# Third small table on the one-hot path, with retuned start-up schedule, chunk staging and load semaphores

A Trainium2 kernel in raw Bass, reviewed for correctness before it was run.

## The reference

~~~python
import numpy as np
import jax
import jax.numpy as jnp
def _softmax(x, axis=-1):
    return jax.nn.softmax(x, axis=axis)
def _gelu(x):
    return jax.nn.gelu(x, approximate=True)
def _silu(x):
    return jax.nn.silu(x)
def _sigmoid(x):
    return jax.nn.sigmoid(x)
def _layernorm(x, axis=-1, eps=1e-05):
    m = jnp.mean(x, axis=axis, keepdims=True)
    v = jnp.var(x, axis=axis, keepdims=True)
    return (x - m) / jnp.sqrt(v + eps)
def _scatter_add(tgt, idx, src, axis=0):
    return tgt.at[idx].add(src)
def _segment_sum(src, seg, n):
    return jax.ops.segment_sum(src, seg, n)
kernel_name = 'mk_dlrm_tower_d1_rec_r8_cdc325'
def setup_inputs(seed: int=0):
    np.random.seed(seed)
    _w = jnp.asarray
    def _rec_inputs():
        import jax
        import jax.numpy as jnp
        _tk = jax.random.key(seed)
        dense_ctx = jax.random.normal(jax.random.fold_in(_tk, 190), (512, 16), jnp.float32)
        ids = jnp.stack([jax.random.randint(jax.random.fold_in(_tk, 200 + f), (512,), 0, v, jnp.int32) for f, v in enumerate([1000, 125000, 1250, 1250, 1250, 125000, 1000, 125000, 1000, 12500, 12500, 1250, 1000, 1250, 1250, 1250, 12500, 12500, 1250, 1250, 1000, 12500, 1250, 1000, 1250, 1250, 1000, 1000, 1000, 1250, 1250, 12500, 1000, 12500, 1000, 1250, 1250, 1250, 1000, 1250])], axis=1)
        tbl_0 = 0.05 * jax.random.normal(jax.random.fold_in(_tk, 500 + 0), (1000, 64), jnp.float32)
        tbl_1 = 0.05 * jax.random.normal(jax.random.fold_in(_tk, 500 + 1), (125000, 64), jnp.float32)
        tbl_2 = 0.05 * jax.random.normal(jax.random.fold_in(_tk, 500 + 2), (1250, 64), jnp.float32)
        tbl_3 = 0.05 * jax.random.normal(jax.random.fold_in(_tk, 500 + 3), (1250, 64), jnp.float32)
        tbl_4 = 0.05 * jax.random.normal(jax.random.fold_in(_tk, 500 + 4), (1250, 64), jnp.float32)
        tbl_5 = 0.05 * jax.random.normal(jax.random.fold_in(_tk, 500 + 5), (125000, 64), jnp.float32)
        tbl_6 = 0.05 * jax.random.normal(jax.random.fold_in(_tk, 500 + 6), (1000, 64), jnp.float32)
        tbl_7 = 0.05 * jax.random.normal(jax.random.fold_in(_tk, 500 + 7), (125000, 64), jnp.float32)
        tbl_8 = 0.05 * jax.random.normal(jax.random.fold_in(_tk, 500 + 8), (1000, 64), jnp.float32)
        tbl_9 = 0.05 * jax.random.normal(jax.random.fold_in(_tk, 500 + 9), (12500, 64), jnp.float32)
        tbl_10 = 0.05 * jax.random.normal(jax.random.fold_in(_tk, 500 + 10), (12500, 64), jnp.float32)
        tbl_11 = 0.05 * jax.random.normal(jax.random.fold_in(_tk, 500 + 11), (1250, 64), jnp.float32)
        tbl_12 = 0.05 * jax.random.normal(jax.random.fold_in(_tk, 500 + 12), (1000, 64), jnp.float32)
        tbl_13 = 0.05 * jax.random.normal(jax.random.fold_in(_tk, 500 + 13), (1250, 64), jnp.float32)
        tbl_14 = 0.05 * jax.random.normal(jax.random.fold_in(_tk, 500 + 14), (1250, 64), jnp.float32)
        tbl_15 = 0.05 * jax.random.normal(jax.random.fold_in(_tk, 500 + 15), (1250, 64), jnp.float32)
        tbl_16 = 0.05 * jax.random.normal(jax.random.fold_in(_tk, 500 + 16), (12500, 64), jnp.float32)
        tbl_17 = 0.05 * jax.random.normal(jax.random.fold_in(_tk, 500 + 17), (12500, 64), jnp.float32)
        tbl_18 = 0.05 * jax.random.normal(jax.random.fold_in(_tk, 500 + 18), (1250, 64), jnp.float32)
        tbl_19 = 0.05 * jax.random.normal(jax.random.fold_in(_tk, 500 + 19), (1250, 64), jnp.float32)
        tbl_20 = 0.05 * jax.random.normal(jax.random.fold_in(_tk, 500 + 20), (1000, 64), jnp.float32)
        tbl_21 = 0.05 * jax.random.normal(jax.random.fold_in(_tk, 500 + 21), (12500, 64), jnp.float32)
        tbl_22 = 0.05 * jax.random.normal(jax.random.fold_in(_tk, 500 + 22), (1250, 64), jnp.float32)
        tbl_23 = 0.05 * jax.random.normal(jax.random.fold_in(_tk, 500 + 23), (1000, 64), jnp.float32)
        tbl_24 = 0.05 * jax.random.normal(jax.random.fold_in(_tk, 500 + 24), (1250, 64), jnp.float32)
        tbl_25 = 0.05 * jax.random.normal(jax.random.fold_in(_tk, 500 + 25), (1250, 64), jnp.float32)
        tbl_26 = 0.05 * jax.random.normal(jax.random.fold_in(_tk, 500 + 26), (1000, 64), jnp.float32)
        tbl_27 = 0.05 * jax.random.normal(jax.random.fold_in(_tk, 500 + 27), (1000, 64), jnp.float32)
        tbl_28 = 0.05 * jax.random.normal(jax.random.fold_in(_tk, 500 + 28), (1000, 64), jnp.float32)
        tbl_29 = 0.05 * jax.random.normal(jax.random.fold_in(_tk, 500 + 29), (1250, 64), jnp.float32)
        tbl_30 = 0.05 * jax.random.normal(jax.random.fold_in(_tk, 500 + 30), (1250, 64), jnp.float32)
        tbl_31 = 0.05 * jax.random.normal(jax.random.fold_in(_tk, 500 + 31), (12500, 64), jnp.float32)
        tbl_32 = 0.05 * jax.random.normal(jax.random.fold_in(_tk, 500 + 32), (1000, 64), jnp.float32)
        tbl_33 = 0.05 * jax.random.normal(jax.random.fold_in(_tk, 500 + 33), (12500, 64), jnp.float32)
        tbl_34 = 0.05 * jax.random.normal(jax.random.fold_in(_tk, 500 + 34), (1000, 64), jnp.float32)
        tbl_35 = 0.05 * jax.random.normal(jax.random.fold_in(_tk, 500 + 35), (1250, 64), jnp.float32)
        tbl_36 = 0.05 * jax.random.normal(jax.random.fold_in(_tk, 500 + 36), (1250, 64), jnp.float32)
        tbl_37 = 0.05 * jax.random.normal(jax.random.fold_in(_tk, 500 + 37), (1250, 64), jnp.float32)
        tbl_38 = 0.05 * jax.random.normal(jax.random.fold_in(_tk, 500 + 38), (1000, 64), jnp.float32)
        tbl_39 = 0.05 * jax.random.normal(jax.random.fold_in(_tk, 500 + 39), (1250, 64), jnp.float32)
        _rk = jax.random.fold_in(_tk, 7)
        W_top1 = 0.0354441 * jax.random.normal(jax.random.fold_in(_tk, 801), (796, 512), jnp.float32)
        W_top2 = 0.0441942 * jax.random.normal(jax.random.fold_in(_tk, 802), (512, 256), jnp.float32)
        W_top3 = 0.0625 * jax.random.normal(jax.random.fold_in(_tk, 803), (256, 1), jnp.float32)
        b_top1 = jnp.zeros((512,), jnp.float32)
        b_top2 = jnp.zeros((256,), jnp.float32)
        return (dense_ctx, ids, tbl_0, tbl_1, tbl_2, tbl_3, tbl_4, tbl_5, tbl_6, tbl_7, tbl_8, tbl_9, tbl_10, tbl_11, tbl_12, tbl_13, tbl_14, tbl_15, tbl_16, tbl_17, tbl_18, tbl_19, tbl_20, tbl_21, tbl_22, tbl_23, tbl_24, tbl_25, tbl_26, tbl_27, tbl_28, tbl_29, tbl_30, tbl_31, tbl_32, tbl_33, tbl_34, tbl_35, tbl_36, tbl_37, tbl_38, tbl_39, W_top1, b_top1, W_top2, b_top2, W_top3)
    dense_ctx, ids, tbl_0, tbl_1, tbl_2, tbl_3, tbl_4, tbl_5, tbl_6, tbl_7, tbl_8, tbl_9, tbl_10, tbl_11, tbl_12, tbl_13, tbl_14, tbl_15, tbl_16, tbl_17, tbl_18, tbl_19, tbl_20, tbl_21, tbl_22, tbl_23, tbl_24, tbl_25, tbl_26, tbl_27, tbl_28, tbl_29, tbl_30, tbl_31, tbl_32, tbl_33, tbl_34, tbl_35, tbl_36, tbl_37, tbl_38, tbl_39, W_top1, b_top1, W_top2, b_top2, W_top3 = _rec_inputs()
    def _L0_rec_setup():
        import jax, jax.numpy as jnp
        import numpy as np
        B, N, E = (1024, 40, 64)
        P = N * (N - 1) // 2
        def _pair_indices(n):
            row, col = ([], [])
            for i in range(n - 1):
                for j in range(i + 1, n):
                    row.append(i)
                    col.append(j)
            return (np.asarray(row), np.asarray(col))
        key = jax.random.key(seed)
        k1, k2 = jax.random.split(key)
        inputs = jax.random.normal(k1, (B, N, E), dtype=jnp.float32)
        std = float(np.sqrt(2.0 / (E + E)))
        param = jax.random.normal(k2, (E, P, E), dtype=jnp.float32) * std
        return {'inputs': inputs, 'param': param}
    _L0_rec_all = _L0_rec_setup()
    _L0_rec_in = {k: v for k, v in _L0_rec_all.items() if k in ('param',)}
    del _L0_rec_all
    return {'dense_ctx': dense_ctx, 'ids': ids, 'tbl_0': tbl_0, 'tbl_1': tbl_1, 'tbl_2': tbl_2, 'tbl_3': tbl_3, 'tbl_4': tbl_4, 'tbl_5': tbl_5, 'tbl_6': tbl_6, 'tbl_7': tbl_7, 'tbl_8': tbl_8, 'tbl_9': tbl_9, 'tbl_10': tbl_10, 'tbl_11': tbl_11, 'tbl_12': tbl_12, 'tbl_13': tbl_13, 'tbl_14': tbl_14, 'tbl_15': tbl_15, 'tbl_16': tbl_16, 'tbl_17': tbl_17, 'tbl_18': tbl_18, 'tbl_19': tbl_19, 'tbl_20': tbl_20, 'tbl_21': tbl_21, 'tbl_22': tbl_22, 'tbl_23': tbl_23, 'tbl_24': tbl_24, 'tbl_25': tbl_25, 'tbl_26': tbl_26, 'tbl_27': tbl_27, 'tbl_28': tbl_28, 'tbl_29': tbl_29, 'tbl_30': tbl_30, 'tbl_31': tbl_31, 'tbl_32': tbl_32, 'tbl_33': tbl_33, 'tbl_34': tbl_34, 'tbl_35': tbl_35, 'tbl_36': tbl_36, 'tbl_37': tbl_37, 'tbl_38': tbl_38, 'tbl_39': tbl_39, 'W_top1': W_top1, 'b_top1': b_top1, 'W_top2': W_top2, 'b_top2': b_top2, 'W_top3': W_top3, 'L0_rec_param': _L0_rec_in['param']}
def reference(dense_ctx, ids, tbl_0, tbl_1, tbl_2, tbl_3, tbl_4, tbl_5, tbl_6, tbl_7, tbl_8, tbl_9, tbl_10, tbl_11, tbl_12, tbl_13, tbl_14, tbl_15, tbl_16, tbl_17, tbl_18, tbl_19, tbl_20, tbl_21, tbl_22, tbl_23, tbl_24, tbl_25, tbl_26, tbl_27, tbl_28, tbl_29, tbl_30, tbl_31, tbl_32, tbl_33, tbl_34, tbl_35, tbl_36, tbl_37, tbl_38, tbl_39, W_top1, b_top1, W_top2, b_top2, W_top3, L0_rec_param):
    import jax
    import jax.numpy as jnp
    def _L0_rec_ref(inputs, param):
        import jax, jax.numpy as jnp
        import numpy as np
        B, N, E = (1024, 40, 64)
        P = N * (N - 1) // 2
        def _pair_indices(n):
            row, col = ([], [])
            for i in range(n - 1):
                for j in range(i + 1, n):
                    row.append(i)
                    col.append(j)
            return (np.asarray(row), np.asarray(col))
        n = inputs.shape[1]
        rowidx, colidx = _pair_indices(n)
        p = inputs[:, rowidx]
        q = inputs[:, colidx]
        out = jnp.einsum('bie,fie,bif->bi', p, param, q)
        return out[:, None, :]
    e = jnp.stack([tbl_0[ids[:, 0]], tbl_1[ids[:, 1]], tbl_2[ids[:, 2]], tbl_3[ids[:, 3]], tbl_4[ids[:, 4]], tbl_5[ids[:, 5]], tbl_6[ids[:, 6]], tbl_7[ids[:, 7]], tbl_8[ids[:, 8]], tbl_9[ids[:, 9]], tbl_10[ids[:, 10]], tbl_11[ids[:, 11]], tbl_12[ids[:, 12]], tbl_13[ids[:, 13]], tbl_14[ids[:, 14]], tbl_15[ids[:, 15]], tbl_16[ids[:, 16]], tbl_17[ids[:, 17]], tbl_18[ids[:, 18]], tbl_19[ids[:, 19]], tbl_20[ids[:, 20]], tbl_21[ids[:, 21]], tbl_22[ids[:, 22]], tbl_23[ids[:, 23]], tbl_24[ids[:, 24]], tbl_25[ids[:, 25]], tbl_26[ids[:, 26]], tbl_27[ids[:, 27]], tbl_28[ids[:, 28]], tbl_29[ids[:, 29]], tbl_30[ids[:, 30]], tbl_31[ids[:, 31]], tbl_32[ids[:, 32]], tbl_33[ids[:, 33]], tbl_34[ids[:, 34]], tbl_35[ids[:, 35]], tbl_36[ids[:, 36]], tbl_37[ids[:, 37]], tbl_38[ids[:, 38]], tbl_39[ids[:, 39]]], axis=1)
    z = _L0_rec_ref(e, L0_rec_param)
    z = z.reshape(z.shape[0], -1)
    h = jnp.concatenate([z, dense_ctx], axis=1)
    h = jnp.maximum(h @ W_top1 + b_top1, 0.0)
    h = jnp.maximum(h @ W_top2 + b_top2, 0.0)
    y = h @ W_top3
    return y
_drawn_inputs = setup_inputs
def setup_inputs(seed=0):
    import zlib
    import numpy as np
    out = dict(_drawn_inputs(seed))
    spreads = {'b_top1': (0.0, 0.1), 'b_top2': (0.0, 0.1)}
    factors = {}
    for name, (base, spread) in spreads.items():
        noise = np.random.default_rng([zlib.crc32(name.encode()), seed]).standard_normal(out[name].shape)
        drawn = base * np.exp(spread * noise) if base else spread * noise
        out[name] = jnp.asarray(drawn.astype(out[name].dtype))
    for name, factor in factors.items():
        out[name] = (out[name] * factor).astype(out[name].dtype)
    return out
~~~

## The kernel before

This version passed the check below.

~~~python
import numpy as np
import concourse.bass as bass
from concourse import mybir
BATCH, FIELDS, EMB, DENSE = 512, 40, 64, 16
H1, H2 = 512, 256
P = 128
BT = BATCH // P
PAIRS = FIELDS * (FIELDS - 1) // 2
SMALL = (0, 6)
VOCAB = 1000
VT = 8
VR = VOCAB // VT
ORDER = [*SMALL, *(f for f in range(FIELDS) if f not in SMALL)]
def is_small(k):
    return ORDER[k] in SMALL
def smalls(k):
    return sum(is_small(x) for x in range(k + 1))
def gathers(k):
    return k + 1 - smalls(k)
TILES = []
for _k in range(1, FIELDS):
    _ms = list(range((_k + 1) // 2))
    TILES += [(_k, m) for m in (_ms if _k % 2 else _ms[::-1])]
NT = len(TILES)
FIRST_TILE = {k: min(t for t, x in enumerate(TILES) if x[0] == k) for k in range(1, FIELDS)}
LAST_TILE = {k: max(t for t, x in enumerate(TILES) if x[0] == k) for k in range(1, FIELDS)}
SLOTS = NT // 2
QUADS = NT // 4
CHUNK = 16
CHUNKS = NT // CHUNK
ZT = 64
ZB = -(-NT // ZT)
W1_CHUNKS = -(-ZB // 2)
ALL_CHUNKS = CHUNKS + W1_CHUNKS
Z_WINDOWS = ZT // 4
DENSE_ROW = 2 * ((NT % ZT) // 4)
SMALL_AT = [k for k in range(FIELDS) if is_small(k)]
GATHERED_AT = [k for k in range(FIELDS) if not is_small(k)]
def pair_index(i, j):
    return i * (2 * FIELDS - i - 1) // 2 + j - i - 1
def z_row(t, half):
    return P * (t // ZT) + 32 * (t % 4) + 2 * ((t % ZT) // 4) + half
def place_in_slot(t):
    a, b = TILES[t - t % 2][1], TILES[t - t % 2 + 1][1]
    return t % 2 if a <= b else 1 - t % 2
Z_BANK, E_BANKS = 6, (7, 4)
EARLY_SLOTS, EARLY_FIELDS = 12, 9
def slot_bank(s):
    return 2 * (s % 2) if s < EARLY_SLOTS else 2 * (s % 3)
def field_bank(k):
    return E_BANKS[k % 2] if k < EARLY_FIELDS else E_BANKS[0]
def last_with(bank_of, n, bank):
    return max((x for x in range(n) if bank_of(x) == bank), default=None)
RAW_RING, HI_RING, LO_RING, STACK_RING = 3, 2, 2, 5
G_RING, D_RING, K_RING, PROD_RING = 6, 3, 4, 6
SINGLE_QUADS = 20
COUPLES = 22
AHEAD = 3
LO_ON_VECTOR = 6
FIRST_CHUNKS = {0: 0, 1: 2, 2: 4, 3: 7}
DOUBLED_AHEAD, LO_LATER = 1, 2
ONEHOT_AHEAD = 1
def lead(k):
    return 1 if k < 6 else 3 if k < COUPLES else 9
def coupled(k):
    return k >= COUPLES
def arrivals(k):
    return sum(not is_small(x) for x in range(k % G_RING, k + 1, G_RING))
def schedule():
    steps, later = [], []
    def add(step, *followers):
        steps.append(step)
        if step[0] in "MT":
            for x in later:
                x[0] -= 1
            while any(x[0] <= 0 for x in later):
                x = next(x for x in later if x[0] <= 0)
                later.remove(x)
                steps.append(x[1])
        later.extend([n, x] for n, x in followers)
    def chunk(c, gap):
        lo_part = [(LO_LATER, ("L", c))] if c < LO_ON_VECTOR else []
        halves = [(gap, ("H", 2 * c)), (2 * gap, ("H", 2 * c + 1))] if c < CHUNKS else []
        add(("W", c), *lo_part, *halves)
    k = quads = 0
    for s in range(SLOTS):
        while k < FIELDS and (k < 2 or 2 * s + 1 >= FIRST_TILE[k] - lead(k)):
            if coupled(k) and any(x[1][0] == "P" for x in later):
                break
            for x in range(len(SMALL)):
                if max(x - ONEHOT_AHEAD, 0) == k:
                    add(("O", x))
            for c, before in FIRST_CHUNKS.items():
                if before == k:
                    chunk(c, 1)
            for x in range(FIELDS):
                if not is_small(x) and not coupled(x) and max(x - DOUBLED_AHEAD, 0) == k:
                    add(("D", x))
            add(("T", k), (1, ("P", k)))
            k += 2 if coupled(k) else 1
        if s and 2 * s % CHUNK == 0:
            chunk(2 * s // CHUNK + AHEAD, 1)
        add(("M", s))
        while quads < QUADS and s >= (2 * quads + 3 if quads < SINGLE_QUADS else 2 * quads + 5):
            for _ in range(1 if quads < SINGLE_QUADS else 2):
                steps.append(("S", quads))
                quads += 1
    return steps + [("W", c) for c in range(CHUNKS + AHEAD, ALL_CHUNKS)] + [("S", q) for q in range(quads, QUADS)]
def pool_order():
    order, c = [], LO_ON_VECTOR
    for k in range(FIELDS):
        if not is_small(k):
            order.append(("gather", k))
        while c < CHUNKS and k >= TILES[CHUNK * (c - AHEAD)][0] + 3:
            order.append(("lo", c))
            c += 1
    return order + [("lo", x) for x in range(c, ALL_CHUNKS)]
def build(nc, tables, ids, ids_row, row_no, chunks, ident, sel, dense_sel, dense, b1, w2, b2, w3, out):
    f32, f32r, i32 = mybir.dt.float32, mybir.dt.float32r, mybir.dt.int32
    ALU = mybir.AluOpType
    ACT = mybir.ActivationFunctionType
    STEPS = schedule()
    from contextlib import ExitStack
    ctx = ExitStack()
    with ctx:
        def sb(name, shape, dt=f32):
            return ctx.enter_context(nc.sbuf_tensor(name, shape, dt))
        def sem(name):
            return ctx.enter_context(nc.semaphore(name))
        row_no_sb = sb("row_no_sb", [P, VT])
        ids_sb = sb("ids_sb", [P, BT, FIELDS], i32)
        ident_sb = sb("ident_sb", [P, P])
        sel_sb = sb("sel_sb", [P, 62])
        dsel_sb = sb("dsel_sb", [DENSE, 32])
        dense_sb = sb("dense_sb", [DENSE, BATCH])
        gathered = sb("gathered", [P, G_RING // 2, BT, 2, EMB])
        twice = sb("twice", [P, D_RING, BT, 2, EMB])
        e_pairs = sb("e_pairs", [P, FIELDS // 2, BATCH])
        e_hi = sb("e_hi", [P, K_RING, BATCH], f32r)
        e_lo = sb("e_lo", [P, K_RING, BATCH], f32r)
        raw = sb("raw", [P, RAW_RING, CHUNK // 2 * P])
        hi = sb("hi", [P, HI_RING, CHUNK // 2 * P], f32r)
        lo = sb("lo", [P, LO_RING, CHUNK // 2 * P], f32r)
        stack = sb("stack", [P, STACK_RING, 2, CHUNK // 2 * P], f32r)
        prod = sb("prod", [P, PROD_RING, 2, BATCH])
        table_parts = [sb(f"table_parts{i}", [VR, VT, 2 * EMB], f32r) for i in range(2)]
        z_parts = sb("z_parts", [P, 2 * ZB, BATCH], f32r)
        z_hi, z_lo = z_parts[:, 0:ZB, :], z_parts[:, ZB:2 * ZB, :]
        w2_sb = sb("w2_sb", [P, H1 // P, H2])
        w3_sb = sb("w3_sb", [P, H2 // P, 1])
        b1_sb = sb("b1_sb", [P, H1 // P])
        b2_sb = sb("b2_sb", [P, H2 // P])
        h1_sb, h2_sb, y_sb = e_pairs[:, 0:4, :], e_pairs[:, 4:6, :], e_pairs[:, 6, 0:BT]
        onehot = z_parts[0:VR, :, :]
        ids_all = [e_pairs[0:VR, 16 + i, :].bitcast(i32) for i in range(2)]
        table_raw = [e_pairs[0:VR, 18 + i, :].rearrange("p (c x) -> p c x", x=EMB) for i in range(2)]
        psum = ctx.enter_context(nc.psum_tensor("psum", [P, 8, BATCH], f32))
        MLP_LOADS = 6
        ids_in, row_no_in, const_in, mlp_in = sem("ids_in"), sem("row_no_in"), sem("const_in"), sem("mlp_in")
        raw_in = [sem(f"raw_in{i}") for i in range(RAW_RING)]
        lo_in = [sem(f"lo_in{i}") for i in range(STACK_RING)]
        field_in = [sem(f"field_in{i}") for i in range(G_RING)]
        hi_done = sem("hi_done")
        hi_stacked = sem("hi_stacked")
        lo_dve, lo_pool = sem("lo_dve"), sem("lo_pool")
        small_in = [sem(f"small_in{i}") for i in range(2)]
        table_hi, table_lo = sem("table_hi"), sem("table_lo")
        onehot_done = sem("onehot_done")
        parts_done, small_pair_done = sem("parts_done"), sem("small_pair_done")
        doubled = sem("doubled")
        lo_doubled = sem("lo_doubled")
        transposed = sem("transposed")
        e_hi_done, e_pair_done = sem("e_hi_done"), sem("e_pair_done")
        e_lo_done = sem("e_lo_done")
        u_done = sem("u_done")
        prod_done = sem("prod_done")
        reduced = sem("reduced")
        z_hi_done, z_lo_done = sem("z_hi_done"), sem("z_lo_done")
        h1_mm, h1_act, h1_dve = sem("h1_mm"), sem("h1_act"), sem("h1_dve")
        h2_mm, h2_act, h2_dve = sem("h2_mm"), sem("h2_act"), sem("h2_dve")
        y_mm, y_done, stored = sem("y_mm"), sem("y_done"), sem("stored")
        block = ctx.enter_context(nc.Block())
        def rows_in(eng, k):
            eng.wait_ge(field_in[k % G_RING], 16 * BT * arrivals(k))
        def lo_ready(eng, c):
            if c < LO_ON_VECTOR:
                eng.wait_ge(lo_dve, c + 1)
            else:
                eng.wait_ge(lo_pool, c + 1 - LO_ON_VECTOR)
        def moved_out(eng, c):
            if c >= LO_RING:
                b = c - LO_RING
                eng.wait_ge(lo_in[b % STACK_RING], 32 * (b // STACK_RING + 1))
        def block_ends(q):
            return (q + 1) % Z_WINDOWS == 0 or q == QUADS - 1
        def parts_ready(eng, k):
            if is_small(k):
                eng.wait_ge(parts_done, smalls(k))
            elif coupled(k):
                eng.wait_ge(lo_doubled, k + 1 - COUPLES)
            else:
                eng.wait_ge(e_lo_done, gathers(k))
        def pairs_ready(eng, k):
            for n, done in ((smalls(k), small_pair_done), (gathers(k), e_pair_done)):
                if n:
                    eng.wait_ge(done, n)
        def place_free(eng, k):
            if k >= K_RING:
                eng.wait_ge(u_done, slots_of_field(k - K_RING))
                if is_small(k - K_RING):
                    eng.wait_ge(small_pair_done, smalls(k - K_RING))
        def field_bank_read(eng, k):
            if is_small(k):
                parts_ready(eng, k)
            else:
                pairs_ready(eng, k)
        def slots_of_field(k):
            return LAST_TILE[max(k, 1)] // 2 + 1
        @block.sync
        def _(sp):
            sp.dma_start(ids_sb[:], ids).then_inc(ids_in, 16)
            def load(c):
                if c >= RAW_RING:
                    sp.wait_ge(hi_stacked, 2 * min(c - RAW_RING + 1, CHUNKS))
                    lo_ready(sp, c - RAW_RING)
                sp.dma_start(raw[:, c % RAW_RING, :], chunks[c]).then_inc(raw_in[c % RAW_RING], 16)
            def load_small(j):
                if j >= 2:
                    sp.wait_ge(onehot_done, VT * (j - 1))
                    sp.wait_ge(table_lo, j - 1)
                sp.dma_start(ids_all[j % 2], ids_row[j:j + 1, :].to_broadcast([VR, BATCH])).then_inc(small_in[j % 2], 16)
                sp.dma_start(table_raw[j % 2], tables[SMALL[j]].rearrange("(p c) x -> p c x", c=VT))\
                  .then_inc(small_in[j % 2], 16)
            sp.dma_start(row_no_sb[:], row_no).then_inc(row_no_in, 16)
            load_small(0)
            load(0)
            load_small(1)
            sp.dma_start(ident_sb[:], ident).then_inc(const_in, 16)
            sp.dma_start(sel_sb[:], sel).then_inc(const_in, 16)
            for c in range(1, RAW_RING):
                load(c)
            small = 2
            for c in range(CHUNKS):
                for _ in range(2):
                    if small < len(SMALL):
                        load_small(small)
                        small += 1
                lo_ready(sp, c)
                if c >= STACK_RING:
                    sp.wait_ge(u_done, (c - STACK_RING + 1) * CHUNK // 2)
                for half in range(2):
                    sp.dma_start(stack[P // 2 * (1 - half):P // 2 * (2 - half), c % STACK_RING, half, :].bitcast(f32),
                                 lo[P // 2 * half:P // 2 * (half + 1), c % LO_RING, :].bitcast(f32))\
                      .then_inc(lo_in[c % STACK_RING], 16)
                if c + RAW_RING < ALL_CHUNKS:
                    load(c + RAW_RING)
                if c == 8:
                    sp.dma_start(dsel_sb[:], dense_sel).then_inc(mlp_in, 16)
                    sp.dma_start(dense_sb[:], dense).then_inc(mlp_in, 16)
                    sp.dma_start(b1_sb[:], b1).then_inc(mlp_in, 16)
                    sp.dma_start(w2_sb[:], w2).then_inc(mlp_in, 16)
                    sp.dma_start(b2_sb[:], b2).then_inc(mlp_in, 16)
                    sp.dma_start(w3_sb[:], w3).then_inc(mlp_in, 16)
            for c in range(CHUNKS + RAW_RING, ALL_CHUNKS):
                load(c)
            sp.wait_ge(y_done, 1)
            sp.dma_start(out, y_sb).then_inc(stored, 16)
            sp.wait_ge(stored, 16)
        @block.gpsimd
        def _(pool):
            pool.wait_ge(ids_in, 16)
            for what, n in pool_order():
                if what == "gather":
                    before = n - G_RING
                    if before >= 0 and coupled(before):
                        pool.wait_ge(transposed, before + 1)
                    elif before >= 0 and not is_small(before):
                        pool.wait_ge(doubled, gathers(before))
                    for bt in range(BT):
                        pool.indirect_dma_start(
                            out=gathered[:, n % G_RING // 2, bt, n % 2, :], out_offset=None, in_=tables[ORDER[n]],
                            in_offset=bass.IndirectOffsetOnAxis(ap=ids_sb[:, bt, ORDER[n]:ORDER[n] + 1], axis=0))\
                            .then_inc(field_in[n % G_RING], 16)
                else:
                    pool.wait_ge(hi_done, n + 1)
                    if n < CHUNKS:
                        moved_out(pool, n)
                        lo_part, hi_part = lo[:, n % LO_RING, :], hi[:, n % HI_RING, :]
                    else:
                        lo_part, hi_part = stack[:, n % STACK_RING, 1, :], stack[:, n % STACK_RING, 0, :]
                    nc.gpsimd.tensor_tensor(lo_part, raw[:, n % RAW_RING, :], hi_part.bitcast(f32), ALU.subtract)\
                      .then_inc(lo_pool, 1)
        @block.scalar
        def _(act):
            def hi_parts(c):
                act.wait_ge(raw_in[c % RAW_RING], 16 * (c // RAW_RING + 1))
                if c < CHUNKS:
                    if c >= HI_RING:
                        lo_ready(act, c - HI_RING)
                    to = hi[:, c % HI_RING, :]
                else:
                    act.wait_ge(u_done, (c - STACK_RING + 1) * CHUNK // 2)
                    to = stack[:, c % STACK_RING, 0, :]
                nc.scalar.copy(to, raw[:, c % RAW_RING, :]).then_inc(hi_done, 1)
            def stack_hi(c, half):
                if c >= STACK_RING:
                    act.wait_ge(u_done, (c - STACK_RING + 1) * CHUNK // 2)
                rows = slice(P // 2 * half, P // 2 * (half + 1))
                nc.scalar.copy(stack[rows, c % STACK_RING, half, :], raw[rows, c % RAW_RING, :]).then_inc(hi_stacked, 1)
            for what, n in STEPS:
                if what == "O":
                    j = smalls(n) - 1
                    act.wait_ge(small_in[j % 2], 32 * (j // 2 + 1))
                    if j >= 2:
                        act.wait_ge(transposed, SMALL_AT[j - 2] + 1)
                    nc.scalar.copy(table_parts[j % 2][:, :, 0:EMB], table_raw[j % 2]).then_inc(table_hi, 1)
                elif what == "T" and is_small(n):
                    act.wait_ge(transposed, n + 1)
                    place_free(act, n)
                    for part, e_part in enumerate((e_hi, e_lo)):
                        for half in range(2):
                            last = nc.scalar.copy(e_part[EMB * half:EMB * (half + 1), n % K_RING, :],
                                                  psum[EMB * part:EMB * (part + 1), field_bank(n), :])
                    last.then_inc(parts_done, 1)
                elif what == "D":
                    g = gathers(n) - 1
                    rows_in(act, n)
                    if g >= D_RING:
                        act.wait_ge(transposed, GATHERED_AT[g - D_RING] + 1)
                    nc.scalar.copy(twice[:, g % D_RING, :, :, :], gathered[:, n % G_RING // 2, :, n % 2, :].rearrange(
                        "p t (o e) -> p t o e", o=1).to_broadcast([P, BT, 2, EMB])).then_inc(doubled, 1)
                elif what == "T" and coupled(n):
                    act.wait_ge(transposed, n + 2)
                    place_free(act, n + 1)
                    for k in (n, n + 1):
                        rows = slice(EMB * (k % 2), EMB * (k % 2 + 1))
                        nc.scalar.copy(e_hi[rows, k % K_RING, :], psum[rows, field_bank(n), :]).then_inc(e_hi_done, 1)
                    for k in (n, n + 1):
                        rows, others = (slice(EMB * h, EMB * (h + 1)) for h in (k % 2, 1 - k % 2))
                        act.wait_ge(e_hi_done, gathers(k))
                        nc.scalar.copy(e_hi[others, k % K_RING, :], e_hi[rows, k % K_RING, :])
                elif what == "P" and coupled(n):
                    for k in (n, n + 1):
                        rows, others = (slice(EMB * h, EMB * (h + 1)) for h in (k % 2, 1 - k % 2))
                        act.wait_ge(e_lo_done, gathers(k))
                        nc.scalar.copy(e_lo[others, k % K_RING, :], e_lo[rows, k % K_RING, :]).then_inc(lo_doubled, 1)
                    nc.scalar.copy(e_pairs[:, n // 2, :], psum[:, field_bank(n), :]).then_inc(e_pair_done, 2)
                elif what == "T":
                    act.wait_ge(transposed, n + 1)
                    place_free(act, n)
                    nc.scalar.copy(e_hi[:, n % K_RING, :], psum[:, field_bank(n), :]).then_inc(e_hi_done, 1)
                elif what == "P" and not is_small(n):
                    parts_ready(act, n)
                    rows = slice(EMB * (n % 2), EMB * (n % 2 + 1))
                    nc.scalar.copy(e_pairs[rows, n // 2, :], psum[rows, field_bank(n), :]).then_inc(e_pair_done, 1)
                elif what == "W":
                    hi_parts(n)
                elif what == "H":
                    stack_hi(n // 2, n % 2)
                elif what == "S" and block_ends(n):
                    act.wait_ge(reduced, n + 1 + (n == QUADS - 1))
                    nc.scalar.copy(z_hi[:, n // Z_WINDOWS, :], psum[:, Z_BANK, :]).then_inc(z_hi_done, 1)
            act.wait_ge(mlp_in, MLP_LOADS * 16)
            for n in range(0, H1 // P, 2):
                act.wait_ge(h1_mm, n + 1)
                nc.scalar.activation(h1_sb[:, n, :], psum[:, n, :], ACT.Relu, bias=b1_sb[:, n:n + 1])\
                  .then_inc(h1_act, 1)
            act.wait_ge(h2_mm, 1)
            nc.scalar.activation(h2_sb[:, 0, :], psum[:, 4, :], ACT.Relu, bias=b2_sb[:, 0:1]).then_inc(h2_act, 1)
            act.wait_ge(y_mm, 1)
            nc.scalar.copy(y_sb, psum[:, 0:BT, 0:1].rearrange("p t o -> p (t o)")).then_inc(y_done, 1)
        @block.vector
        def _(dve):
            for what, n in STEPS:
                if what == "L":
                    dve.wait_ge(hi_done, n + 1)
                    moved_out(dve, n)
                    nc.vector.tensor_tensor(lo[:, n % LO_RING, :], raw[:, n % RAW_RING, :],
                                            hi[:, n % HI_RING, :].bitcast(f32), ALU.subtract).then_inc(lo_dve, 1)
                elif what == "O":
                    j = smalls(n) - 1
                    dve.wait_ge(small_in[j % 2], 32 * (j // 2 + 1))
                    dve.wait_ge(row_no_in, 16)
                    dve.wait_ge(table_hi, j + 1)
                    nc.vector.tensor_tensor(table_parts[j % 2][:, :, EMB:2 * EMB], table_raw[j % 2],
                                            table_parts[j % 2][:, :, 0:EMB].bitcast(f32), ALU.subtract)\
                      .then_inc(table_lo, 1)
                    for i in range(VT * j, VT * (j + 1)):
                        if i >= 2 * ZB and (i == VT * j or (i - 2 * ZB) % VT == 0):
                            dve.wait_ge(transposed, SMALL_AT[(i - 2 * ZB) // VT] + 1)
                        nc.vector.tensor_scalar(onehot[:, i % (2 * ZB), :], ids_all[j % 2],
                                                row_no_sb[0:VR, i % VT:i % VT + 1], None, ALU.is_equal)\
                          .then_inc(onehot_done, 1)
                elif what == "P" and is_small(n):
                    parts_ready(dve, n)
                    rows = slice(EMB * (n % 2), EMB * (n % 2 + 1))
                    nc.vector.tensor_tensor(e_pairs[rows, n // 2, :], e_hi[rows, n % K_RING, :].bitcast(f32),
                                            e_lo[rows, n % K_RING, :].bitcast(f32), ALU.add).then_inc(small_pair_done, 1)
                elif what == "T" and coupled(n):
                    for k in (n, n + 1):
                        rows = slice(EMB * (k % 2), EMB * (k % 2 + 1))
                        dve.wait_ge(e_hi_done, gathers(n + 1))
                        nc.vector.tensor_tensor(e_lo[rows, k % K_RING, :], psum[rows, field_bank(n), :],
                                                e_hi[rows, k % K_RING, :].bitcast(f32), ALU.subtract)\
                          .then_inc(e_lo_done, 1)
                elif what == "T" and not is_small(n):
                    dve.wait_ge(e_hi_done, gathers(n))
                    nc.vector.tensor_tensor(e_lo[:, n % K_RING, :], psum[:, field_bank(n), :],
                                            e_hi[:, n % K_RING, :].bitcast(f32), ALU.subtract)\
                      .then_inc(e_lo_done, 1)
                elif what == "M":
                    dve.wait_ge(u_done, n + 1)
                    pairs_ready(dve, TILES[2 * n + 1][0])
                    if n >= PROD_RING:
                        dve.wait_ge(reduced, (n - PROD_RING) // 2 + 1)
                    m = sorted((TILES[2 * n][1], TILES[2 * n + 1][1]))
                    if m[0] == m[1]:
                        e = e_pairs[:, m[0]:m[0] + 1, :].to_broadcast([P, 2, BATCH])
                    else:
                        e = e_pairs[:, m[0]:m[1] + 1, :]
                    u = slot_bank(n)
                    nc.vector.tensor_tensor(prod[:, n % PROD_RING, :, :], psum[:, u:u + 2, :], e, ALU.mult)\
                      .then_inc(prod_done, 1)
                elif what == "S" and block_ends(n):
                    b = n // Z_WINDOWS
                    dve.wait_ge(z_hi_done, b + 1)
                    nc.vector.tensor_tensor(z_lo[:, b, :], psum[:, Z_BANK, :], z_hi[:, b, :].bitcast(f32),
                                            ALU.subtract).then_inc(z_lo_done, 1)
            dve.wait_ge(mlp_in, MLP_LOADS * 16)
            for n in range(1, H1 // P, 2):
                dve.wait_ge(h1_mm, n + 1)
                nc.vector.tensor_scalar(h1_sb[:, n, :], psum[:, n, :], b1_sb[:, n:n + 1], 0.0, ALU.add, ALU.max)\
                  .then_inc(h1_dve, 1)
            dve.wait_ge(h2_mm, 2)
            nc.vector.tensor_scalar(h2_sb[:, 1, :], psum[:, 5, :], b2_sb[:, 1:2], 0.0, ALU.add, ALU.max)\
              .then_inc(h2_dve, 1)
        @block.tensor
        def _(pe):
            pe.wait_ge(const_in, 32)
            def transpose_field(k):
                before = last_with(field_bank, k, field_bank(k))
                if before is not None:
                    field_bank_read(pe, before)
                if is_small(k):
                    j = smalls(k) - 1
                    pe.wait_ge(table_lo, j + 1)
                    for c in range(VT):
                        i = VT * j + c
                        pe.wait_ge(onehot_done, i + 1)
                        last = nc.tensor.matmul(psum[:, field_bank(k), :], table_parts[j % 2][:, c, :],
                                                onehot[:, i % (2 * ZB), :], start=(c == 0), stop=(c == VT - 1))
                elif coupled(k):
                    rows_in(pe, k)
                    rows_in(pe, k + 1)
                    for bt in range(BT):
                        last = nc.tensor.transpose(psum[:, field_bank(k), P * bt:P * (bt + 1)],
                                                   gathered[:, k % G_RING // 2, bt, :, :].rearrange("p o e -> p (o e)"),
                                                   ident_sb[:])
                else:
                    g = gathers(k) - 1
                    pe.wait_ge(doubled, g + 1)
                    for bt in range(BT):
                        last = nc.tensor.transpose(psum[:, field_bank(k), P * bt:P * (bt + 1)],
                                                   twice[:, g % D_RING, bt, :, :].rearrange("p o e -> p (o e)"), ident_sb[:])
                last.then_inc(transposed, 2 if coupled(k) else 1)
            def multiply_slot(s):
                before = last_with(slot_bank, s, slot_bank(s))
                if before is not None:
                    pe.wait_ge(prod_done, before + 1)
                elif slot_bank(s) == E_BANKS[1]:
                    field_bank_read(pe, last_with(field_bank, FIELDS, E_BANKS[1]))
                for t in (2 * s, 2 * s + 1):
                    k = TILES[t][0]
                    c, u = t // CHUNK, t % CHUNK // 2
                    if t % CHUNK == 0:
                        pe.wait_ge(hi_stacked, 2 * (c + 1))
                        pe.wait_ge(lo_in[c % STACK_RING], 32 * (c // STACK_RING + 1))
                    if t == FIRST_TILE[k]:
                        parts_ready(pe, k)
                    weights = stack[:, c % STACK_RING, t % 2, P * u:P * (u + 1)]
                    bank = psum[:, slot_bank(s) + place_in_slot(t), :]
                    nc.tensor.matmul(bank, weights, e_hi[:, k % K_RING, :], start=True, stop=False)
                    last = nc.tensor.matmul(bank, weights, e_lo[:, k % K_RING, :], start=False, stop=True)
                last.then_inc(u_done, 1)
            def reduce_quad(q):
                w = q % Z_WINDOWS
                pe.wait_ge(prod_done, 2 * q + 2)
                if q and w == 0:
                    pe.wait_ge(z_lo_done, q // Z_WINDOWS)
                last_window = Z_WINDOWS - 1 if q < QUADS - QUADS % Z_WINDOWS else QUADS % Z_WINDOWS - 1
                for g in range(4):
                    t = 4 * q + g
                    last = nc.tensor.matmul(psum[32 * g:32 * g + 32, Z_BANK, :], sel_sb[:, 30 - 2 * w:62 - 2 * w],
                                            prod[:, (t // 2) % PROD_RING, place_in_slot(t), :],
                                            start=(w == 0), stop=(w == last_window and (g > 0 or q < QUADS - 1)),
                                            skip_group_check=True)
                last.then_inc(reduced, 1)
            for what, n in STEPS:
                if what == "T":
                    transpose_field(n)
                elif what == "M":
                    multiply_slot(n)
                elif what == "S":
                    reduce_quad(n)
            pe.wait_ge(mlp_in, MLP_LOADS * 16)
            nc.tensor.matmul(psum[0:32, Z_BANK, :], dsel_sb[:], dense_sb[:], start=False, stop=True,
                             skip_group_check=True).then_inc(reduced, 1)
            pe.wait_ge(prod_done, SLOTS)
            for b in range(ZB):
                c = CHUNKS + b // 2
                pe.wait_ge(lo_pool, c + 1 - LO_ON_VECTOR)
                pe.wait_ge(z_lo_done, b + 1)
                for n in range(H1 // P):
                    at = H1 * (b % 2) + P * n
                    w_hi, w_lo = (stack[:, c % STACK_RING, part, at:at + P] for part in range(2))
                    nc.tensor.matmul(psum[:, n, :], w_hi, z_hi[:, b, :], start=(b == 0), stop=False)
                    nc.tensor.matmul(psum[:, n, :], w_hi, z_lo[:, b, :], start=False, stop=False)
                    mm = nc.tensor.matmul(psum[:, n, :], w_lo, z_hi[:, b, :], start=False, stop=(b == ZB - 1))
                    if b == ZB - 1:
                        mm.then_inc(h1_mm, 1)
            for c in range(H1 // P):
                pe.wait_ge(h1_dve if c % 2 else h1_act, c // 2 + 1)
                for n in range(H2 // P):
                    mm = nc.tensor.matmul(psum[:, 4 + n, :], w2_sb[:, c, P * n:P * (n + 1)], h1_sb[:, c, :],
                                          start=(c == 0), stop=(c == H1 // P - 1))
                    if c == H1 // P - 1:
                        mm.then_inc(h2_mm, 1)
            for c in range(H2 // P):
                pe.wait_ge(h2_dve if c else h2_act, 1)
                for bt in range(BT):
                    mm = nc.tensor.matmul(psum[:, bt, 0:1], h2_sb[:, c, P * bt:P * (bt + 1)], w3_sb[:, c, :],
                                          start=(c == 0), stop=(c == H2 // P - 1))
            mm.then_inc(y_mm, 1)
def kernel(**inputs):
    import concourse.bacc as bacc
    from concourse.bass_utils import run_bass_kernel_spmd
    x = {k: np.asarray(v) for k, v in inputs.items()}
    param = x["L0_rec_param"]
    swapped = param.transpose(2, 1, 0)
    pairs = np.full((NT, 2), PAIRS)
    weights = np.zeros((EMB, NT, 2, EMB), param.dtype)
    for t, (k, m) in enumerate(TILES):
        for h in range(2):
            if 2 * m + h < k:
                a, b = ORDER[2 * m + h], ORDER[k]
                pairs[t, h] = pair_index(min(a, b), max(a, b))
                weights[:, t, h, :] = (param if a < b else swapped)[:, pairs[t, h], :]
    param = weights.reshape(EMB, CHUNKS, CHUNK // 2, 2, P).transpose(1, 3, 0, 2, 4).reshape(CHUNKS, P, CHUNK // 2 * P)
    rows = np.full(ZB * P, PAIRS + DENSE)
    for t in range(NT):
        for h in range(2):
            if pairs[t, h] < PAIRS:
                rows[z_row(t, h)] = pairs[t, h]
    rows[(ZB - 1) * P + DENSE_ROW:(ZB - 1) * P + DENSE_ROW + DENSE] = PAIRS + np.arange(DENSE)
    w1 = x["W_top1"]
    w1 = np.concatenate([w1, np.zeros((1, H1), w1.dtype)])[np.append(rows, np.full((2 * W1_CHUNKS - ZB) * P, len(w1)))]
    w1 = w1.reshape(W1_CHUNKS, 2, P, H1).transpose(0, 2, 1, 3).reshape(W1_CHUNKS, P, 2 * H1)
    chunks = np.concatenate([param, w1])
    sel = np.zeros((P, 62), np.float32)
    sel[:EMB, 30] = 1
    sel[EMB:, 31] = 1
    dense_sel = np.zeros((DENSE, 32), np.float32)
    dense_sel[np.arange(DENSE), DENSE_ROW + np.arange(DENSE)] = 1
    arrays = {f"tbl{k}": x[f"tbl_{k}"] for k in range(FIELDS)}
    arrays |= {
        "idx": x["ids"].reshape(BT, P, FIELDS).transpose(1, 0, 2),
        "chunks": chunks, "row_no": np.arange(P * VT, dtype=np.float32).reshape(P, VT),
        "ids_row": x["ids"].T[list(SMALL)], "ident": np.eye(P, dtype=np.float32), "sel": sel, "dense_sel": dense_sel,
        "dense": x["dense_ctx"].T, "b1": x["b_top1"].reshape(H1 // P, P).T,
        "w2": x["W_top2"].reshape(H1 // P, P, H2).transpose(1, 0, 2), "b2": x["b_top2"].reshape(H2 // P, P).T,
        "w3": x["W_top3"].reshape(H2 // P, P, 1).transpose(1, 0, 2),
    }
    arrays = {f"in_{n}": np.ascontiguousarray(a) for n, a in arrays.items()}
    nc = bacc.Bacc("TRN2", target_bir_lowering=False, num_devices=1)
    ap = {n: nc.dram_tensor(n, a.shape, mybir.dt.from_np(a.dtype), kind="ExternalInput").ap() for n, a in arrays.items()}
    y = nc.dram_tensor("out_y", (P, BT), mybir.dt.float32, kind="ExternalOutput").ap()
    build(nc, [ap[f"in_tbl{k}"] for k in range(FIELDS)],
          *(ap[f"in_{n}"] for n in ("idx", "ids_row", "row_no", "chunks", "ident", "sel", "dense_sel", "dense", "b1", "w2", "b2", "w3")), y)
    result = run_bass_kernel_spmd(nc, [arrays], core_ids=[0])
    return result.results[0]["out_y"].T.reshape(BATCH, 1)
~~~

## The change

The version moves one more 1000-row table from gathers to the one-hot matmul path, so the opening phase waits on fewer indirect DMAs. It splits the id and table loads, and the identity and selector loads, onto separate semaphores so that each engine waits only for what it reads. It also retunes the schedule: chunk 1 is rounded earlier, the two stacking copies of a chunk are spread over more steps, slots move to three PSUM bank pairs sooner, and coupled fields start at 20.

~~~diff
--- before.py
+++ after.py
@@ -5,9 +5,9 @@
 H1, H2 = 512, 256
 P = 128
 BT = BATCH // P
 PAIRS = FIELDS * (FIELDS - 1) // 2
-SMALL = (0, 6)
+SMALL = (0, 6, 8)
 VOCAB = 1000
 VT = 8
 VR = VOCAB // VT
 ORDER = [*SMALL, *(f for f in range(FIELDS) if f not in SMALL)]
@@ -43,24 +43,26 @@
 def place_in_slot(t):
     a, b = TILES[t - t % 2][1], TILES[t - t % 2 + 1][1]
     return t % 2 if a <= b else 1 - t % 2
 Z_BANK, E_BANKS = 6, (7, 4)
-EARLY_SLOTS, EARLY_FIELDS = 12, 9
+EARLY_SLOTS, EARLY_FIELDS = 8, 9
 def slot_bank(s):
     return 2 * (s % 2) if s < EARLY_SLOTS else 2 * (s % 3)
 def field_bank(k):
     return E_BANKS[k % 2] if k < EARLY_FIELDS else E_BANKS[0]
 def last_with(bank_of, n, bank):
     return max((x for x in range(n) if bank_of(x) == bank), default=None)
 RAW_RING, HI_RING, LO_RING, STACK_RING = 3, 2, 2, 5
-G_RING, D_RING, K_RING, PROD_RING = 6, 3, 4, 6
-SINGLE_QUADS = 20
-COUPLES = 22
+G_RING, D_RING, K_RING = 6, 3, 4
+PROD_RING = 6
+ONEHOT_AHEAD, DOUBLED_AHEAD = 1, 1
+FIRST_CHUNKS = {0: 0, 1: 1, 2: 5, 3: 8}
 AHEAD = 3
-LO_ON_VECTOR = 6
-FIRST_CHUNKS = {0: 0, 1: 2, 2: 4, 3: 7}
-DOUBLED_AHEAD, LO_LATER = 1, 2
-ONEHOT_AHEAD = 1
+LO_ON_VECTOR = 4
+LO_LATER, STACKED_LATER = 1, (1, 5)
+POOL_LATER = 7
+SINGLE_QUADS = 24
+COUPLES = 20
 def lead(k):
     return 1 if k < 6 else 3 if k < COUPLES else 9
 def coupled(k):
     return k >= COUPLES
@@ -77,11 +79,11 @@
                 x = next(x for x in later if x[0] <= 0)
                 later.remove(x)
                 steps.append(x[1])
         later.extend([n, x] for n, x in followers)
-    def chunk(c, gap):
+    def chunk(c):
         lo_part = [(LO_LATER, ("L", c))] if c < LO_ON_VECTOR else []
-        halves = [(gap, ("H", 2 * c)), (2 * gap, ("H", 2 * c + 1))] if c < CHUNKS else []
+        halves = [(n, ("H", 2 * c + half)) for half, n in enumerate(STACKED_LATER)] if c < CHUNKS else []
         add(("W", c), *lo_part, *halves)
     k = quads = 0
     for s in range(SLOTS):
         while k < FIELDS and (k < 2 or 2 * s + 1 >= FIRST_TILE[k] - lead(k)):
@@ -91,16 +93,16 @@
                 if max(x - ONEHOT_AHEAD, 0) == k:
                     add(("O", x))
             for c, before in FIRST_CHUNKS.items():
                 if before == k:
-                    chunk(c, 1)
+                    chunk(c)
             for x in range(FIELDS):
                 if not is_small(x) and not coupled(x) and max(x - DOUBLED_AHEAD, 0) == k:
                     add(("D", x))
             add(("T", k), (1, ("P", k)))
             k += 2 if coupled(k) else 1
         if s and 2 * s % CHUNK == 0:
-            chunk(2 * s // CHUNK + AHEAD, 1)
+            chunk(2 * s // CHUNK + AHEAD)
         add(("M", s))
         while quads < QUADS and s >= (2 * quads + 3 if quads < SINGLE_QUADS else 2 * quads + 5):
             for _ in range(1 if quads < SINGLE_QUADS else 2):
                 steps.append(("S", quads))
@@ -110,9 +112,9 @@
     order, c = [], LO_ON_VECTOR
     for k in range(FIELDS):
         if not is_small(k):
             order.append(("gather", k))
-        while c < CHUNKS and k >= TILES[CHUNK * (c - AHEAD)][0] + 3:
+        while c < CHUNKS and k >= TILES[CHUNK * (c - AHEAD)][0] + POOL_LATER:
             order.append(("lo", c))
             c += 1
     return order + [("lo", x) for x in range(c, ALL_CHUNKS)]
 def build(nc, tables, ids, ids_row, row_no, chunks, ident, sel, dense_sel, dense, b1, w2, b2, w3, out):
@@ -155,15 +157,17 @@
         ids_all = [e_pairs[0:VR, 16 + i, :].bitcast(i32) for i in range(2)]
         table_raw = [e_pairs[0:VR, 18 + i, :].rearrange("p (c x) -> p c x", x=EMB) for i in range(2)]
         psum = ctx.enter_context(nc.psum_tensor("psum", [P, 8, BATCH], f32))
         MLP_LOADS = 6
-        ids_in, row_no_in, const_in, mlp_in = sem("ids_in"), sem("row_no_in"), sem("const_in"), sem("mlp_in")
+        ids_in, row_no_in, mlp_in = sem("ids_in"), sem("row_no_in"), sem("mlp_in")
+        ident_in, sel_in = sem("ident_in"), sem("sel_in")
         raw_in = [sem(f"raw_in{i}") for i in range(RAW_RING)]
         lo_in = [sem(f"lo_in{i}") for i in range(STACK_RING)]
         field_in = [sem(f"field_in{i}") for i in range(G_RING)]
         hi_done = sem("hi_done")
         hi_stacked = sem("hi_stacked")
         lo_dve, lo_pool = sem("lo_dve"), sem("lo_pool")
+        small_ids_in = [sem(f"small_ids_in{i}") for i in range(2)]
         small_in = [sem(f"small_in{i}") for i in range(2)]
         table_hi, table_lo = sem("table_hi"), sem("table_lo")
         onehot_done = sem("onehot_done")
         parts_done, small_pair_done = sem("parts_done"), sem("small_pair_done")
@@ -227,17 +231,18 @@
             def load_small(j):
                 if j >= 2:
                     sp.wait_ge(onehot_done, VT * (j - 1))
                     sp.wait_ge(table_lo, j - 1)
-                sp.dma_start(ids_all[j % 2], ids_row[j:j + 1, :].to_broadcast([VR, BATCH])).then_inc(small_in[j % 2], 16)
+                sp.dma_start(ids_all[j % 2], ids_row[j:j + 1, :].to_broadcast([VR, BATCH]))\
+                  .then_inc(small_ids_in[j % 2], 16)
                 sp.dma_start(table_raw[j % 2], tables[SMALL[j]].rearrange("(p c) x -> p c x", c=VT))\
                   .then_inc(small_in[j % 2], 16)
             sp.dma_start(row_no_sb[:], row_no).then_inc(row_no_in, 16)
             load_small(0)
             load(0)
             load_small(1)
-            sp.dma_start(ident_sb[:], ident).then_inc(const_in, 16)
-            sp.dma_start(sel_sb[:], sel).then_inc(const_in, 16)
+            sp.dma_start(ident_sb[:], ident).then_inc(ident_in, 16)
+            sp.dma_start(sel_sb[:], sel).then_inc(sel_in, 16)
             for c in range(1, RAW_RING):
                 load(c)
             small = 2
             for c in range(CHUNKS):
@@ -309,9 +314,9 @@
                 nc.scalar.copy(stack[rows, c % STACK_RING, half, :], raw[rows, c % RAW_RING, :]).then_inc(hi_stacked, 1)
             for what, n in STEPS:
                 if what == "O":
                     j = smalls(n) - 1
-                    act.wait_ge(small_in[j % 2], 32 * (j // 2 + 1))
+                    act.wait_ge(small_in[j % 2], 16 * (j // 2 + 1))
                     if j >= 2:
                         act.wait_ge(transposed, SMALL_AT[j - 2] + 1)
                     nc.scalar.copy(table_parts[j % 2][:, :, 0:EMB], table_raw[j % 2]).then_inc(table_hi, 1)
                 elif what == "T" and is_small(n):
@@ -378,20 +383,21 @@
                     nc.vector.tensor_tensor(lo[:, n % LO_RING, :], raw[:, n % RAW_RING, :],
                                             hi[:, n % HI_RING, :].bitcast(f32), ALU.subtract).then_inc(lo_dve, 1)
                 elif what == "O":
                     j = smalls(n) - 1
-                    dve.wait_ge(small_in[j % 2], 32 * (j // 2 + 1))
+                    dve.wait_ge(small_ids_in[j % 2], 16 * (j // 2 + 1))
                     dve.wait_ge(row_no_in, 16)
-                    dve.wait_ge(table_hi, j + 1)
-                    nc.vector.tensor_tensor(table_parts[j % 2][:, :, EMB:2 * EMB], table_raw[j % 2],
-                                            table_parts[j % 2][:, :, 0:EMB].bitcast(f32), ALU.subtract)\
-                      .then_inc(table_lo, 1)
                     for i in range(VT * j, VT * (j + 1)):
                         if i >= 2 * ZB and (i == VT * j or (i - 2 * ZB) % VT == 0):
                             dve.wait_ge(transposed, SMALL_AT[(i - 2 * ZB) // VT] + 1)
                         nc.vector.tensor_scalar(onehot[:, i % (2 * ZB), :], ids_all[j % 2],
                                                 row_no_sb[0:VR, i % VT:i % VT + 1], None, ALU.is_equal)\
                           .then_inc(onehot_done, 1)
+                        if i == VT * j + 1:
+                            dve.wait_ge(table_hi, j + 1)
+                            nc.vector.tensor_tensor(table_parts[j % 2][:, :, EMB:2 * EMB], table_raw[j % 2],
+                                                    table_parts[j % 2][:, :, 0:EMB].bitcast(f32), ALU.subtract)\
+                              .then_inc(table_lo, 1)
                 elif what == "P" and is_small(n):
                     parts_ready(dve, n)
                     rows = slice(EMB * (n % 2), EMB * (n % 2 + 1))
                     nc.vector.tensor_tensor(e_pairs[rows, n // 2, :], e_hi[rows, n % K_RING, :].bitcast(f32),
@@ -435,9 +441,8 @@
             nc.vector.tensor_scalar(h2_sb[:, 1, :], psum[:, 5, :], b2_sb[:, 1:2], 0.0, ALU.add, ALU.max)\
               .then_inc(h2_dve, 1)
         @block.tensor
         def _(pe):
-            pe.wait_ge(const_in, 32)
             def transpose_field(k):
                 before = last_with(field_bank, k, field_bank(k))
                 if before is not None:
                     field_bank_read(pe, before)
@@ -457,8 +462,10 @@
                                                    gathered[:, k % G_RING // 2, bt, :, :].rearrange("p o e -> p (o e)"),
                                                    ident_sb[:])
                 else:
                     g = gathers(k) - 1
+                    if g == 0:
+                        pe.wait_ge(ident_in, 16)
                     pe.wait_ge(doubled, g + 1)
                     for bt in range(BT):
                         last = nc.tensor.transpose(psum[:, field_bank(k), P * bt:P * (bt + 1)],
                                                    twice[:, g % D_RING, bt, :, :].rearrange("p o e -> p (o e)"), ident_sb[:])
@@ -483,8 +490,10 @@
                     last = nc.tensor.matmul(bank, weights, e_lo[:, k % K_RING, :], start=False, stop=True)
                 last.then_inc(u_done, 1)
             def reduce_quad(q):
                 w = q % Z_WINDOWS
+                if q == 0:
+                    pe.wait_ge(sel_in, 16)
                 pe.wait_ge(prod_done, 2 * q + 2)
                 if q and w == 0:
                     pe.wait_ge(z_lo_done, q // Z_WINDOWS)
                 last_window = Z_WINDOWS - 1 if q < QUADS - QUADS % Z_WINDOWS else QUADS % Z_WINDOWS - 1
~~~

## The check

The check is the build for the chip, then a run in the instruction-level simulator with its race detector on. The run must end, and the outputs must be finite and agree with the reference within bounds. The ways it can end:

A. it passes
B. a data race: two accesses to the same memory (SBUF, PSUM or DRAM) that nothing orders, a PSUM bank conflict among them
C. a semaphore race: a wait that different increments can meet, or an increment or clear that is not ordered with a wait and can change what the wait sees
D. deadlock or hang: instructions wait on each other for ever, whether the build finds the cycle, the simulator stops, or the run times out
E. NaN or inf turns up in an output or on the way
F. wrong values: finite, but they differ from the reference by more than the check allows
G. a read of memory that was never written or still holds another tile's data, or an access out of bounds
H. the build refuses the kernel: no space, an operand or instruction that the hardware rules do not allow, or a check of the builder such as low-precision accumulation
I. the chip stops the program with an error

## The review, before the run

**Chunk staging (least trusted place).** `STACKED_LATER = (1, 5)` releases the second stacking copy five M/T steps after `W`. `FIRST_CHUNKS` now puts chunk 0 at k=0 and chunk 1 at k=1. Tracing `schedule()`:

- k=0: O0 O1 W0 T0, which releases L0 and H0. H1 has 4 steps left.
- k=1: O2 W1 T1, which releases P0, L1 and H2. H1 has 3 left.
- k=2: D3 T2 P1. H1 has 2 left.
- k=3: D4 T3 P2. H1 has 1 left.
- s=0: M0, and only then H1 and P3.

ScalarE therefore stacks H0, H2, H1, H3. `stack_hi` increments the one counter `hi_stacked` in that order. `multiply_slot(0)` waits `pe.wait_ge(hi_stacked, 2 * (c + 1))`, which is 2. H0 (chunk 0, half 0) and H2 (chunk 1, half 0) meet it. The old gaps of 1 and 2, with chunk 1 at k=2, kept chunk order.

Slot 0's second tile reads `stack[:, 0, 1, 0:128]`. Rows 64 to 127 of it are written only by H1. The other waits of M0 are `lo_in[0] >= 32` and `parts_done >= 2`, then 3. None of them follows H1, because ScalarE reaches H1 only after T2, D4 and T3. TensorE's read and ScalarE's write are unordered, and the read most likely comes first, on bytes never written.

The same count also guards `raw`. `load(3)` waits `hi_stacked >= 2` and `lo_ready(0)`, then overwrites `raw[:, 0, :]`. H1 still has to read rows 64 to 127 of chunk 0 there. That is a second unordered pair, a DMA write against a ScalarE read. Later chunks are at least eight slots apart, so only the start inverts.

**Semaphore kind.** All `hi_stacked` increments come from ScalarE in program order. The count is well defined but names the wrong copy, so this is a memory race rather than a semaphore race.

**Third small table.** `load_small(2)` reuses `ids_all[0]` and `table_raw[0]` after `onehot_done >= 8` and `table_lo >= 1`, which cover all readers. `small_in[0]` and `small_ids_in[0]` each reach 32, matching `16 * (j // 2 + 1)`. VectorE reads `table_raw` behind `table_hi`, which ScalarE raises after its own `small_in` wait. Safe.

**One-hot ring of 14.** i=14 waits transposed 1, i=16 waits 1, i=22 waits 2. Slots 0–1, 2–7 and 8–9 are free by then. TensorE T0 and T1 need only O0 and O1, so there is no cycle.

**PSUM banks.** With `EARLY_SLOTS` = 8, slot 8 is the first user of banks 4–5 and waits for field 7 through `field_bank_read`. P7 precedes M8 in the schedule. Slots 9 and 10 wait on `prod_done` 7 and 8. Safe.

**Split constants.** `ident_in` is awaited at the first gathered transpose, and `sel_in` at quad 0. All later uses are behind them on TensorE. Safe.

**Coupling at 20.** Pairs start even. Gather 26 waits transposed 21, and T20 adds 2. `arrivals` excludes positions 0, 1 and 2. Safe.

**Pool order.** With `POOL_LATER` = 7, lo 4 follows gather 15. W4 comes at slot 8 and needs field 10's gather at most. No cycle found.

**Numerics and shapes.** The hi/lo split is unchanged, and table 8 has 1000 rows, as `VOCAB` requires.

**Which report comes first.** The unordered stack and `raw` accesses should be reported by the race detector around H1. The alternative is that NaN from the unwritten weights is refused at the matmul before that.

Chances: A 2%, B 65%, C 4%, D 2%, E 13%, F 2%, G 11%, H 1%, I 0%.

Forecast: B

## The result

The version read memory that it had not written, or went out of bounds.

~~~text
RuntimeError: Attempt to read data for sbuf tensor stack (id: 20) accessed memory that's partially uninitialized
~~~

## The repair

A later version passed the same check. Against the failing version:

~~~diff
--- before.py
+++ after.py
@@ -164,7 +164,7 @@
         lo_in = [sem(f"lo_in{i}") for i in range(STACK_RING)]
         field_in = [sem(f"field_in{i}") for i in range(G_RING)]
         hi_done = sem("hi_done")
-        hi_stacked = sem("hi_stacked")
+        hi_stacked = [sem(f"hi_stacked{half}") for half in range(2)]
         lo_dve, lo_pool = sem("lo_dve"), sem("lo_pool")
         small_ids_in = [sem(f"small_ids_in{i}") for i in range(2)]
         small_in = [sem(f"small_in{i}") for i in range(2)]
@@ -191,6 +191,9 @@
                 eng.wait_ge(lo_dve, c + 1)
             else:
                 eng.wait_ge(lo_pool, c + 1 - LO_ON_VECTOR)
+        def stacked(eng, c):
+            for half in range(2):
+                eng.wait_ge(hi_stacked[half], c + 1)
         def moved_out(eng, c):
             if c >= LO_RING:
                 b = c - LO_RING
@@ -225,7 +228,7 @@
             sp.dma_start(ids_sb[:], ids).then_inc(ids_in, 16)
             def load(c):
                 if c >= RAW_RING:
-                    sp.wait_ge(hi_stacked, 2 * min(c - RAW_RING + 1, CHUNKS))
+                    stacked(sp, min(c - RAW_RING, CHUNKS - 1))
                     lo_ready(sp, c - RAW_RING)
                 sp.dma_start(raw[:, c % RAW_RING, :], chunks[c]).then_inc(raw_in[c % RAW_RING], 16)
             def load_small(j):
@@ -311,7 +314,8 @@
                 if c >= STACK_RING:
                     act.wait_ge(u_done, (c - STACK_RING + 1) * CHUNK // 2)
                 rows = slice(P // 2 * half, P // 2 * (half + 1))
-                nc.scalar.copy(stack[rows, c % STACK_RING, half, :], raw[rows, c % RAW_RING, :]).then_inc(hi_stacked, 1)
+                nc.scalar.copy(stack[rows, c % STACK_RING, half, :], raw[rows, c % RAW_RING, :])\
+                  .then_inc(hi_stacked[half], 1)
             for what, n in STEPS:
                 if what == "O":
                     j = smalls(n) - 1
@@ -480,7 +484,7 @@
                     k = TILES[t][0]
                     c, u = t // CHUNK, t % CHUNK // 2
                     if t % CHUNK == 0:
-                        pe.wait_ge(hi_stacked, 2 * (c + 1))
+                        stacked(pe, c)
                         pe.wait_ge(lo_in[c % STACK_RING], 32 * (c // STACK_RING + 1))
                     if t == FIRST_TILE[k]:
                         parts_ready(pe, k)
~~~

## Which parts matter

Each of these was run through the same check:

- only the part of the repair at lines 194 to 194 (from `def moved_out(eng, c):`) of the failing version: read memory that it had not written, or went out of bounds, as before

## Why

**The fault.** The counter `hi_stacked` carries both halves of every chunk. It is trusted to mean "both halves of chunk c are in place" at `pe.wait_ge(hi_stacked, 2 * (c + 1))`. That holds for every chunk only if ScalarE stacks in chunk order. The change breaks that order with `STACKED_LATER = (1, 5)`, because chunk 1 starts before the five steps of H1 have passed. That is so with the new `FIRST_CHUNKS` entry `1: 1`, and by the same count it would be so with the old entry `1: 2`.

**The order, counted from `schedule()`.** A follower leaves `later` after its number of M or T steps.
- k=0: W0 queues H0 with 1 and H1 with 5. T0 releases H0, and H1 has 4 left.
- k=1: W1 queues H2 with 1. T1 releases H2, and H1 has 3 left.
- T2 and T3 leave H1 at 2, then 1.
- M0 brings H1 to 0, so H1 is placed after M0. H3 follows T4.

ScalarE therefore runs H0, H2, H1, H3. After H0 and H2 the counter is 2, although chunk 0 has only half 0.

**The read.** TensorE reaches slot 0 after T3. Its waits are 2 on `hi_stacked`, 32 on `lo_in[0]`, and `parts_done` up to 3. None of them follows H1. Tile 1 then reads `stack[:, 0, 1, 0:128]`. The lo DMA of half 1 has written rows 0 to 63. Rows 64 to 127 belong to H1, which ScalarE reaches only after D4 and T3. Ring place 0 had never been used, so those rows were never written, which matches "accessed memory that's partially uninitialized". The tool names `stack` but no instruction, so the exact matmul is derived from the code. Tile 0 reads only half 0, which is complete. Chunk 1 waits for 4, which does include all four copies.

**The same count guards `raw`.** `load(3)` passes at `hi_stacked` 2 plus `lo_ready` of chunk 0. It may then overwrite `raw[:, 0, :]` while H1 still has to read rows 64 to 127. No run above shows this second hazard.

**The repair.** It makes one semaphore per half. `stack_hi` increments `hi_stacked[half]`, and `stacked` waits for `c + 1` on both. The gap of each half is constant and the W steps come in chunk order, so each counter advances in chunk order. Slot 0 now waits for `hi_stacked[1]` at 1, which only H1 can give. This adds the missing order and is a cure, not a silenced check. It makes no cycle: before H1, ScalarE needs T3, and TensorE issues T3 before M0.

The read is cured by three pieces together: the list of semaphores, the increment by half, and `stacked(pe, c)`. The line `stacked(sp, min(c - RAW_RING, CHUNKS - 1))` closes the `raw` hazard. It also had to change because the semaphore became a list. The definition of `stacked` alone failed as before, as expected, since nothing calls it. No run separates the TensorE wait from the load wait.

The third table, the bank timing, the coupling point and the split load semaphores are unchanged by the repair, and the later version that keeps them passed, so they are not the cause.

## On a chip

It could do harm: the code leaves TensorE's read unordered with ScalarE's copy, and the page "Trainium Architecture — The Big Picture" of the Trainium skill says engines run in parallel, synchronise only through semaphores, and that unsynchronised access to the same memory is a real hazard. Odd tiles of chunk 0 could be multiplied by whatever those SBUF rows held, and H1 could copy chunk 3's weights from `raw`, giving wrong values. No chip run is shown.

## The review in hindsight

The review found the cause, with the order H0, H2, H1, H3 and the unwritten rows 64 to 127, but forecast B. The result is G, to which it gave 11%.

The step that went wrong is "The unordered stack and `raw` accesses should be reported by the race detector around H1." The review had written earlier "the read most likely comes first, on bytes never written". If so, the read is executed before H1 exists as a second access, and a check on unwritten memory can stop the run there. The review named a stop at the matmul only as the alternative, and did not weigh the two moments against each other. The code gives them: M0 precedes H1 in `STEPS`, ScalarE has D4 and T3 still to do, and this is the first use of ring place 0. The review also expected NaN as the other outcome, ahead of a refused read.

One supporting claim is wrong. "Later chunks are at least eight slots apart" does not hold for chunks 2, 3 and 4. W3 comes at slot 6 and W4 at slot 8, so H7 and H8 are both released at M8. Order survives only because H7 stands earlier in `later`. The conclusion that only the start inverts still holds.

## What to carry to other kernels

When one semaphore counts the steps of several items, a wait for a running total proves that an item is done only if every set of increments that can reach that total includes all of that item's. After any change to delays or start points, list the increments in the producer's order and check which ones meet each wait. Where parts may interleave, give each part its own counter, provided that part alone advances in order. In the simulator, if a too-early read meets a ring place on its first use and runs before the write, a report of unwritten memory can come before any report of a race.
